# A change to a kernel

A Trainium2 kernel in raw Bass. Each change is traced through the code before it is run; then its result is given, and at the end why.

## The inputs

From the reference program:

~~~python
kernel_name = 'mk_cond_resid_d1_seqx_r2_45fdf4'
_drawn_inputs = setup_inputs
def setup_inputs(seed: int=0):
    np.random.seed(seed)
    _w = jnp.asarray
    def _rec_inputs():
        import jax
        import jax.numpy as jnp
        _rk = jax.random.key(seed)
        x = -0.000125 + 0.9999 * jax.random.normal(jax.random.fold_in(_rk, 1), (32, 512, 512), jnp.float32)
        _lenS = 512 - jax.random.randint(jax.random.fold_in(_rk, 7), (32,), 0, max(1, 512 // 4) + 1, jnp.int32)
        _lenS2 = 512 - jax.random.randint(jax.random.fold_in(_rk, 8), (32,), 0, max(1, 512 // 4) + 1, jnp.int32)
        cond_1024 = -0.00493535 + 1.00056 * jax.random.normal(jax.random.fold_in(_rk, 11), (32, 512), jnp.float32)
        return (x, cond_1024)
    x, cond_1024 = _rec_inputs()
    def _L0_cond_setup():
        import jax, jax.numpy as jnp
        import numpy as np
        import math
        N, T, D, H = (64, 256, 512, 512)
        key = jax.random.key(seed)
        k1, k2, k3, k4 = jax.random.split(key, 4)
        x = jax.random.normal(k1, (N, T, D), dtype=jnp.float32)
        h0 = jax.random.normal(k2, (N, H), dtype=jnp.float32)
        Wx = jax.random.normal(k3, (D, 4 * H), dtype=jnp.float32) / math.sqrt(D)
        Wh = jax.random.normal(k4, (H, 4 * H), dtype=jnp.float32) / math.sqrt(H)
        b = jnp.zeros((4 * H,), dtype=jnp.float32)
        return {'x': x, 'h0': h0, 'Wx': Wx, 'Wh': Wh, 'b': b}
    _L0_cond_all = _L0_cond_setup()
    _L0_cond_in = {k: v for k, v in _L0_cond_all.items() if k in ('Wx', 'Wh', 'b')}
    del _L0_cond_all
    return {'x': x, 'cond_1024': cond_1024, 'L0_cond_Wx': _L0_cond_in['Wx'], 'L0_cond_Wh': _L0_cond_in['Wh'], 'L0_cond_b': _L0_cond_in['b']}
def setup_inputs(seed=0):
    import zlib
    import numpy as np
    out = dict(_drawn_inputs(seed))
    spreads = {'L0_cond_b': (0.0, 0.1)}
    factors = {}
    for name, (base, spread) in spreads.items():
        noise = np.random.default_rng([zlib.crc32(name.encode()), seed]).standard_normal(out[name].shape)
        drawn = base * np.exp(spread * noise) if base else spread * noise
        out[name] = jnp.asarray(drawn.astype(out[name].dtype))
    for name, factor in factors.items():
        out[name] = (out[name] * factor).astype(out[name].dtype)
    return out
~~~

## The kernel

This version passes the check below.

~~~python
from contextlib import ExitStack
import concourse.bass as bass
from concourse import mybir
ALU = mybir.AluOpType
ACT = mybir.ActivationFunctionType
F32 = mybir.dt.float32
F16 = mybir.dt.float16
P = 128
GATES = 4
WSCALE = 64.0
CHUNK = 16
SLOTS = 4
HEAD = 8
def lstm_residual(nc, x, h0, w_x, w_h, bias, out):
    N, T, D = x.shape
    H = h0.shape[1]
    J = D // P
    assert D == H and J * N == P and w_x.shape[1] == GATES * H
    G = GATES * P
    RING = CHUNK * SLOTS
    assert T % RING == 0 and T >= 2 * RING
    CHUNKS = T // CHUNK
    UNSCALE = 1.0 / WSCALE
    x_v = [x[:, :, j * P:(j + 1) * P] for j in range(J)]
    out_v = [out[:, :, j * P:(j + 1) * P] for j in range(J)]
    w_v = [w[k * P:(k + 1) * P, :] for w in (w_x, w_h) for k in range(J)]
    with ExitStack() as ctx:
        def sb(name, shape, dt):
            return ctx.enter_context(nc.sbuf_tensor(name, shape, dt))
        def psum(name, shape, dt):
            return ctx.enter_context(nc.psum_tensor(name, shape, dt))
        def sem(name):
            return ctx.enter_context(nc.semaphore(name))
        w_hi = sb("w_hi", [P, 2, J, J, G], F16)
        w_lo = sb("w_lo", [P, 2, J, J, G], F16)
        w_raw = sb("w_raw", [P, 2 * J, GATES * H], F32)
        bias_raw = sb("bias_raw", [P, G], F32)
        bias_sc = sb("bias_sc", [P, G], F32)
        ident = sb("ident", [P, P], F16)
        x_ring = sb("x_ring", [P, RING * P], F32)
        h0_raw = sb("h0_raw", [P, P], F32)
        x_parts = sb("x_parts", [P, 2, 2, P], F16)
        xT = sb("xT", [P, 2, 2, P], F16)
        h_hi = sb("h_hi", [P, P], F16)
        h_lo = sb("h_lo", [P, P], F16)
        h_full = sb("h_full", [P, P], F32)
        hT_hi = sb("hT_hi", [P, P], F16)
        hT_lo = sb("hT_lo", [P, P], F16)
        i_f = sb("i_f", [P, 2 * P], F32)
        o_gate = sb("o_gate", [P, P], F32)
        g_c = sb("g_c", [P, 2 * P], F32)
        prods = sb("prods", [P, 2 * P], F32)
        tanh_c = sb("tanh_c", [P, P], F32)
        gates = [psum(f"gates{p}", [P, G], F32) for p in range(2)]
        xT_ps = [psum(f"xT_ps{p}", [P, 2 * P], F16) for p in range(2)]
        hT_hi_ps = psum("hT_hi_ps", [P, P], F16)
        hT_lo_ps = psum("hT_lo_ps", [P, P], F16)
        w_loaded = [sem(f"w_loaded{n}") for n in range(2 * J)]
        small_loaded = sem("small_loaded")
        ident_zeroed = sem("ident_zeroed")
        ident_ready = sem("ident_ready")
        w_hi_ready = sem("w_hi_ready")
        w_lo_ready = sem("w_lo_ready")
        bias_ready = sem("bias_ready")
        banks_open = sem("banks_open")
        c_zeroed = sem("c_zeroed")
        x_loaded = sem("x_loaded")
        out_stored = sem("out_stored")
        x_hi_ready = sem("x_hi_ready")
        x_lo_ready = sem("x_lo_ready")
        xT_in_psum = sem("xT_in_psum")
        xT_ready = sem("xT_ready")
        seeded = sem("seeded")
        gates_ready = sem("gates_ready")
        ifg_ready = sem("ifg_ready")
        o_ready = sem("o_ready")
        prods_ready = sem("prods_ready")
        c_ready = sem("c_ready")
        tanh_c_ready = sem("tanh_c_ready")
        h_hi_ready = sem("h_hi_ready")
        h_full_ready = sem("h_full_ready")
        h_lo_ready = sem("h_lo_ready")
        hT_hi_in_psum = sem("hT_hi_in_psum")
        hT_lo_in_psum = sem("hT_lo_in_psum")
        hT_hi_ready = sem("hT_hi_ready")
        hT_lo_ready = sem("hT_lo_ready")
        out_ready = sem("out_ready")
        block = ctx.enter_context(nc.Block())
        @block.sync
        def _(sp):
            def load(slot, t0):
                for j in range(J):
                    dst = x_ring[j * N:(j + 1) * N, slot * CHUNK * P:(slot + 1) * CHUNK * P]
                    sp.dma_start(dst.rearrange("n (t f) -> n t f", f=P),
                                 x_v[j][:, bass.ds(t0, CHUNK), :]).then_inc(x_loaded, 16)
            def store(slot, t0):
                for j in range(J):
                    src = x_ring[j * N:(j + 1) * N, slot * CHUNK * P:(slot + 1) * CHUNK * P]
                    sp.dma_start(out_v[j][:, bass.ds(t0, CHUNK), :],
                                 src.rearrange("n (t f) -> n t f", f=P)).then_inc(out_stored, 16)
            load(0, 0)
            for k in range(J):
                sp.dma_start(w_raw[:, k, :], w_v[k]).then_inc(w_loaded[k], 16)
            for k in range(J, 2 * J):
                sp.dma_start(w_raw[:, k, :], w_v[k]).then_inc(w_loaded[k], 16)
            for c in range(1, SLOTS - 1):
                sp.wait_ge(x_loaded, 16 * J * c)
                load(c, c * CHUNK)
            def turn(c, slot, stores_before, loads_ahead):
                if loads_ahead:
                    if stores_before:
                        sp.wait_ge(out_stored, c * (16 * J))
                    sp.wait_ge(x_loaded, (c + (SLOTS - 1)) * (16 * J))
                    load((slot + SLOTS - 1) % SLOTS, (c + (SLOTS - 1)) * CHUNK)
                sp.wait_ge(out_ready, (c + 1) * CHUNK)
                store(slot, c * CHUNK)
            for c in range(SLOTS):
                turn(c, c, c > 0, True)
            with sp.Fori(1, CHUNKS // SLOTS - 1) as r:
                for slot in range(SLOTS):
                    turn(r * SLOTS + slot, slot, True, True)
            for slot in range(SLOTS):
                turn(CHUNKS - SLOTS + slot, slot, True, slot == 0)
            sp.wait_ge(out_stored, CHUNKS * 16 * J)
        @block.gpsimd
        def _(pool):
            for j in range(J):
                src = bias.rearrange("(o g f) -> o g f", o=1, g=GATES)[:, :, j * P:(j + 1) * P]
                pool.dma_start(bias_raw[j * N:(j + 1) * N, :].rearrange("n (g f) -> n g f", g=GATES),
                               src.broadcast_to([N, GATES, P])).then_inc(small_loaded, 16)
                pool.dma_start(h0_raw[j * N:(j + 1) * N, :],
                               h0[:, j * P:(j + 1) * P]).then_inc(small_loaded, 16)
            nc.gpsimd.memset(ident[:, :], 0.0).then_inc(ident_zeroed, 1)
            pool.wait_ge(ident_zeroed, 1)
            nc.gpsimd.affine_select(out=ident[:, :], in_=ident[:, :], compare_op=ALU.not_equal, fill=1.0,
                                    base=0, pattern=[[-1, P]], channel_multiplier=1).then_inc(ident_ready, 1)
        @block.tensor
        def _(pe):
            def pack(t_parity, part, k, stationary, w, last=False):
                for j in range(J):
                    mm = nc.tensor.matmul(gates[t_parity][j * N:(j + 1) * N, :],
                                          stationary[:, k * N:(k + 1) * N], w[:, part, k, j, :],
                                          start=False, stop=last, skip_group_check=True)
                return mm
            def x_packs(parity):
                x_hi, x_lo = xT[:, parity, 0, :], xT[:, parity, 1, :]
                return ([(x_hi, w_hi, k) for k in range(J)] + [(x_hi, w_lo, k) for k in range(J)]
                        + [(x_lo, w_hi, k) for k in range(J)])
            def x_project(parity, some):
                for stationary, w, k in x_packs(parity)[some]:
                    pack(parity, 0, k, stationary, w)
            def transpose_x(t, parity):
                pe.wait_ge(x_lo_ready, t + 1)
                nc.tensor.transpose(xT_ps[parity][:, 0:P], x_parts[:, parity, 0, :], ident[:, :])
                nc.tensor.transpose(xT_ps[parity][:, P:2 * P], x_parts[:, parity, 1, :],
                                    ident[:, :]).then_inc(xT_in_psum, 1)
            def transpose_h(ready, part, to, done, count):
                pe.wait_ge(ready, count)
                nc.tensor.transpose(to[:, :], part[:, :], ident[:, :]).then_inc(done, 1)
            def step(t, parity, more=True):
                pe.wait_ge(hT_hi_ready, t + 1)
                for k in range(J):
                    pack(parity, 1, k, hT_hi, w_hi)
                if more:
                    transpose_x(t + 1, 1 - parity)
                for k in range(J):
                    pack(parity, 1, k, hT_hi, w_lo)
                pe.wait_ge(hT_lo_ready, t + 1)
                for k in range(J):
                    mm = pack(parity, 1, k, hT_lo, w_hi, last=(k == J - 1))
                mm.then_inc(gates_ready, 1)
                if more:
                    pe.wait_ge(seeded, t + 2)
                    pe.wait_ge(xT_ready, t + 2)
                    x_project(1 - parity, slice(0, HEAD))
                    transpose_h(h_hi_ready, h_hi, hT_hi_ps, hT_hi_in_psum, t + 2)
                    x_project(1 - parity, slice(HEAD, None))
                    transpose_h(h_lo_ready, h_lo, hT_lo_ps, hT_lo_in_psum, t + 2)
            pe.wait_ge(ident_ready, 1)
            transpose_x(0, 0)
            transpose_h(h_hi_ready, h_hi, hT_hi_ps, hT_hi_in_psum, 1)
            transpose_h(h_lo_ready, h_lo, hT_lo_ps, hT_lo_in_psum, 1)
            pe.wait_ge(w_hi_ready, 1)
            for p in range(2):
                mm = nc.tensor.matmul(gates[p][:, :], ident[:, :], w_hi[:, 0, 0, 0, :], start=True, stop=True)
            mm.then_inc(banks_open, 1)
            pe.wait_ge(seeded, 1)
            pe.wait_ge(xT_ready, 1)
            pe.wait_ge(w_lo_ready, J)
            x_project(0, slice(0, None))
            pe.wait_ge(w_lo_ready, 2 * J)
            with pe.Fori(0, T - 2, 2) as t:
                step(t, 0)
                step(t + 1, 1)
            step(T - 2, 0)
            step(T - 1, 1, more=False)
        @block.scalar
        def _(act):
            def seed(parity):
                nc.scalar.activation(gates[parity][:, :], bias_sc[:, :], ACT.Copy).then_inc(seeded, 1)
            def evacuate_x(t, parity):
                act.wait_ge(xT_in_psum, t + 1)
                nc.scalar.activation(xT[:, parity, :, :].rearrange("p a b -> p (a b)"), xT_ps[parity][:, :],
                                     ACT.Copy).then_inc(xT_ready, 1)
            def evacuate_h(count):
                act.wait_ge(hT_hi_in_psum, count)
                nc.scalar.activation(hT_hi[:, :], hT_hi_ps[:, :], ACT.Copy).then_inc(hT_hi_ready, 1)
            def step(t, parity, more=True, seeds=True):
                if more:
                    evacuate_x(t + 1, 1 - parity)
                act.wait_ge(gates_ready, t + 1)
                bank = gates[parity]
                nc.scalar.activation(g_c[:, 0:P], bank[:, 3 * P:4 * P], ACT.Tanh, scale=UNSCALE)
                nc.scalar.activation(i_f[:, :], bank[:, 0:2 * P], ACT.Sigmoid,
                                     scale=UNSCALE).then_inc(ifg_ready, 1)
                nc.scalar.activation(o_gate[:, :], bank[:, 2 * P:3 * P], ACT.Sigmoid,
                                     scale=UNSCALE).then_inc(o_ready, 1)
                act.wait_ge(c_ready, t + 1)
                nc.scalar.activation(tanh_c[:, :], g_c[:, P:2 * P], ACT.Tanh).then_inc(tanh_c_ready, 1)
                if more:
                    evacuate_h(t + 2)
                if seeds:
                    seed(parity)
            act.preload_act_table_set("sigmoid_and_others")
            for n in range(2 * J):
                act.wait_ge(w_loaded[n], 16)
                src = w_raw[:, n, :].rearrange("p (g j f) -> p j g f", g=GATES, j=J)
                dst = w_hi[:, n // J, n % J, :, :].rearrange("p j (g f) -> p j g f", g=GATES)
                for j in range(J):
                    a = nc.scalar.activation(dst[:, j, :, :], src[:, j, :, :], ACT.Copy, scale=WSCALE)
                a.then_inc(w_hi_ready, 1)
                if n == J - 1:
                    act.wait_ge(small_loaded, 2 * 16 * J)
                    nc.scalar.activation(bias_sc[:, :], bias_raw[:, :], ACT.Copy,
                                         scale=WSCALE).then_inc(bias_ready, 1)
                    act.wait_ge(bias_ready, 1)
                    act.wait_ge(banks_open, 1)
                    seed(0)
                    seed(1)
                    evacuate_x(0, 0)
            evacuate_h(1)
            with act.Fori(0, T - 2, 2) as t:
                step(t, 0)
                step(t + 1, 1)
            step(T - 2, 0, seeds=False)
            step(T - 1, 1, more=False, seeds=False)
        @block.vector
        def _(dve):
            def split_x(t, parity):
                at = x_ring[:, bass.ds((t % RING) * P, P)]
                nc.vector.tensor_copy(x_parts[:, parity, 0, :], at).then_inc(x_hi_ready, 1)
                dve.wait_ge(x_hi_ready, t + 1)
                nc.vector.tensor_tensor(x_parts[:, parity, 1, :], at, x_parts[:, parity, 0, :],
                                        ALU.subtract).then_inc(x_lo_ready, 1)
            def evacuate_h(count):
                dve.wait_ge(hT_lo_in_psum, count)
                nc.vector.tensor_copy(hT_lo[:, :], hT_lo_ps[:, :]).then_inc(hT_lo_ready, 1)
            def step(t, parity, split_chunk=None, more=True, split=True):
                dve.wait_ge(ifg_ready, t + 1)
                nc.vector.tensor_tensor(prods[:, :], i_f[:, :], g_c[:, :], ALU.mult).then_inc(prods_ready, 1)
                dve.wait_ge(prods_ready, t + 1)
                nc.vector.tensor_tensor(g_c[:, P:2 * P], prods[:, 0:P], prods[:, P:2 * P],
                                        ALU.add).then_inc(c_ready, 1)
                dve.wait_ge(o_ready, t + 1)
                dve.wait_ge(tanh_c_ready, t + 1)
                if more:
                    nc.vector.tensor_tensor(h_hi[:, :], o_gate[:, :], tanh_c[:, :],
                                            ALU.mult).then_inc(h_hi_ready, 1)
                nc.vector.tensor_tensor(h_full[:, :], o_gate[:, :], tanh_c[:, :],
                                        ALU.mult).then_inc(h_full_ready, 1)
                dve.wait_ge(h_full_ready, t + 1)
                if more:
                    dve.wait_ge(h_hi_ready, t + 2)
                    nc.vector.tensor_tensor(h_lo[:, :], h_full[:, :], h_hi[:, :],
                                            ALU.subtract).then_inc(h_lo_ready, 1)
                    evacuate_h(t + 2)
                if split:
                    split_x(t + 2, parity)
                at = x_ring[:, bass.ds((t % RING) * P, P)]
                nc.vector.tensor_tensor(at, at, h_full[:, :], ALU.add).then_inc(out_ready, 1)
            nc.vector.memset(g_c[:, P:2 * P], 0.0).then_inc(c_zeroed, 1)
            dve.wait_ge(x_loaded, 16 * J)
            split_x(0, 0)
            split_x(1, 1)
            dve.wait_ge(small_loaded, 2 * 16 * J)
            nc.vector.tensor_copy(h_hi[:, :], h0_raw[:, :]).then_inc(h_hi_ready, 1)
            dve.wait_ge(h_hi_ready, 1)
            nc.vector.tensor_tensor(h_lo[:, :], h0_raw[:, :], h_hi[:, :], ALU.subtract).then_inc(h_lo_ready, 1)
            evacuate_h(1)
            for n in range(2 * J):
                dve.wait_ge(w_hi_ready, n + 1)
                src = w_raw[:, n, :].rearrange("p (g j f) -> p j g f", g=GATES, j=J)
                hi = w_hi[:, n // J, n % J, :, :].rearrange("p j (g f) -> p j g f", g=GATES)
                lo = w_lo[:, n // J, n % J, :, :].rearrange("p j (g f) -> p j g f", g=GATES)
                for j in range(J):
                    s = nc.vector.scalar_tensor_tensor(out=lo[:, j, :, :], in0=src[:, j, :, :], scalar=WSCALE,
                                                       in1=hi[:, j, :, :], op0=ALU.mult, op1=ALU.subtract)
                s.then_inc(w_lo_ready, 1)
            dve.wait_ge(c_zeroed, 1)
            with dve.Fori(0, T - CHUNK, CHUNK) as t0:
                with dve.Fori(0, CHUNK - 2, 2) as s:
                    step(t0 + s, 0)
                    step(t0 + s + 1, 1)
                dve.wait_ge(x_loaded, (t0 + 2 * CHUNK) * J)
                step(t0 + CHUNK - 2, 0)
                step(t0 + CHUNK - 1, 1)
            with dve.Fori(T - CHUNK, T - 2, 2) as t:
                step(t, 0)
                step(t + 1, 1)
            step(T - 2, 0, split=False)
            step(T - 1, 1, more=False, split=False)
_INS = ['x', 'cond_1024', 'L0_cond_Wx', 'L0_cond_Wh', 'L0_cond_b']
def kernel(**inputs):
    import numpy as _np
    import concourse.bacc as _bacc
    from concourse import mybir as _mybir
    from concourse.bass_utils import run_bass_kernel_spmd as _run
    nc = _bacc.Bacc("TRN2", target_bir_lowering=False, num_devices=1)
    arrays, args = {}, []
    for name in _INS:
        a = _np.ascontiguousarray(inputs[name])
        arrays[f"in_{name}_dram"] = a
        args.append(nc.dram_tensor(f"in_{name}_dram", a.shape, _mybir.dt.from_np(a.dtype), kind="ExternalInput").ap())
    o = nc.dram_tensor("out_0_dram", inputs['x'].shape, _mybir.dt.float32, kind="ExternalOutput").ap()
    lstm_residual(nc, *args, o)
    r = _run(nc, [arrays], core_ids=[0])
    return r.results[0]["out_0_dram"]
~~~

## The check

Each version is built for the chip and then run in the instruction-level simulator with its race detector on. The run must end, and the outputs must be finite and agree with the reference within bounds. A version can fail by a data race, a semaphore race, a deadlock, NaN or inf, wrong values, a read of memory that it has not written, or a refusal by the build. The simulator fills memory that was never written with NaN and refuses most reads of bytes that still belong to an earlier tile. The race detector takes semaphore waits and drains, with what follows from them, as order. Queue order serves between TensorE's matmuls and transposes, except in the row-tile case below; on another engine it does not order a compute instruction's write after an earlier compute instruction's read, whatever the distance. It also counts as data races, when nothing orders them, two engines on one PSUM bank and 32-partition quadrant, reads included; two matmuls from different row tiles of one tiling mode into one bank and quadrant; and two Pool instructions in which different Q7 cores both read or both write the same 16 partitions, the cores being counted from each operand's start partition. A wait on an engine's compute instruction covers its earlier compute instructions. Most reads of SBUF or PSUM bytes last written under another tensor's name are refused, padding included.

## Change 1, to the kernel above

~~~diff
--- before.py
+++ after.py
@@ -8,18 +8,26 @@
 P = 128
 GATES = 4
 WSCALE = 64.0
-CHUNK = 16
+BODY = 8
 SLOTS = 4
-HEAD = 8
+ITEM_AHEAD = 6
+XT_AHEAD = 10
+SPLIT_AHEAD = 11
+HEAD = 10
 def lstm_residual(nc, x, h0, w_x, w_h, bias, out):
     N, T, D = x.shape
     H = h0.shape[1]
     J = D // P
     assert D == H and J * N == P and w_x.shape[1] == GATES * H
     G = GATES * P
-    RING = CHUNK * SLOTS
-    assert T % RING == 0 and T >= 2 * RING
-    CHUNKS = T // CHUNK
+    GROUP = P // N
+    assert GROUP == J and BODY == 2 * GROUP
+    RING = BODY * SLOTS
+    CHUNKS = T // BODY
+    TAIL = 2 * BODY
+    assert T % BODY == 0 and T >= 2 * RING and SPLIT_AHEAD < TAIL
+    X_DMA = 16 * J
+    MOVE_DMA = 16 * GROUP
     UNSCALE = 1.0 / WSCALE
     x_v = [x[:, :, j * P:(j + 1) * P] for j in range(J)]
     out_v = [out[:, :, j * P:(j + 1) * P] for j in range(J)]
@@ -33,14 +41,16 @@
             return ctx.enter_context(nc.semaphore(name))
         w_hi = sb("w_hi", [P, 2, J, J, G], F16)
         w_lo = sb("w_lo", [P, 2, J, J, G], F16)
-        w_raw = sb("w_raw", [P, 2 * J, GATES * H], F32)
-        bias_raw = sb("bias_raw", [P, G], F32)
-        bias_sc = sb("bias_sc", [P, G], F32)
+        w_raw = sb("w_raw", [P, J, GATES * H], F32)
+        bias_raw = sb("bias_raw", [P, J, G], F32)
+        bias_sc = sb("bias_sc", [P, J, G], F32)
         ident = sb("ident", [P, P], F16)
         x_ring = sb("x_ring", [P, RING * P], F32)
         h0_raw = sb("h0_raw", [P, P], F32)
         x_parts = sb("x_parts", [P, 2, 2, P], F16)
-        xT = sb("xT", [P, 2, 2, P], F16)
+        xT = sb("xT", [P, 2, 2, J, GROUP, N], F16)
+        xw_stage = sb("xw_stage", [P, 2, G], F32)
+        xw = sb("xw", [P, 2, GROUP, G], F32)
         h_hi = sb("h_hi", [P, P], F16)
         h_lo = sb("h_lo", [P, P], F16)
         h_full = sb("h_full", [P, P], F32)
@@ -52,11 +62,13 @@
         prods = sb("prods", [P, 2 * P], F32)
         tanh_c = sb("tanh_c", [P, P], F32)
         gates = [psum(f"gates{p}", [P, G], F32) for p in range(2)]
+        xw_ps = [psum(f"xw_ps{p}", [P, G], F32) for p in range(2)]
         xT_ps = [psum(f"xT_ps{p}", [P, 2 * P], F16) for p in range(2)]
         hT_hi_ps = psum("hT_hi_ps", [P, P], F16)
         hT_lo_ps = psum("hT_lo_ps", [P, P], F16)
         w_loaded = [sem(f"w_loaded{n}") for n in range(2 * J)]
-        small_loaded = sem("small_loaded")
+        bias_loaded = sem("bias_loaded")
+        h0_loaded = sem("h0_loaded")
         ident_zeroed = sem("ident_zeroed")
         ident_ready = sem("ident_ready")
         w_hi_ready = sem("w_hi_ready")
@@ -70,6 +82,9 @@
         x_lo_ready = sem("x_lo_ready")
         xT_in_psum = sem("xT_in_psum")
         xT_ready = sem("xT_ready")
+        xw_in_psum = sem("xw_in_psum")
+        xw_staged = sem("xw_staged")
+        xw_moved = [sem(f"xw_moved{p}") for p in range(2)]
         seeded = sem("seeded")
         gates_ready = sem("gates_ready")
         ifg_ready = sem("ifg_ready")
@@ -86,130 +101,166 @@
         hT_lo_ready = sem("hT_lo_ready")
         out_ready = sem("out_ready")
         block = ctx.enter_context(nc.Block())
+        def steps(eng, step):
+            with eng.Fori(0, T - TAIL, BODY) as t0:
+                for s in range(BODY):
+                    step(t0 + s, s, TAIL)
+            for t in range(T - TAIL, T):
+                step(t, t % BODY, T - 1 - t)
         @block.sync
         def _(sp):
-            def load(slot, t0):
-                for j in range(J):
-                    dst = x_ring[j * N:(j + 1) * N, slot * CHUNK * P:(slot + 1) * CHUNK * P]
-                    sp.dma_start(dst.rearrange("n (t f) -> n t f", f=P),
-                                 x_v[j][:, bass.ds(t0, CHUNK), :]).then_inc(x_loaded, 16)
-            def store(slot, t0):
-                for j in range(J):
-                    src = x_ring[j * N:(j + 1) * N, slot * CHUNK * P:(slot + 1) * CHUNK * P]
-                    sp.dma_start(out_v[j][:, bass.ds(t0, CHUNK), :],
-                                 src.rearrange("n (t f) -> n t f", f=P)).then_inc(out_stored, 16)
+            def in_ring(j, slot):
+                rows = x_ring[j * N:(j + 1) * N, bass.ds(slot * (BODY * P), BODY * P)]
+                return rows.rearrange("n (t f) -> n t f", f=P)
+            def load(c, slot):
+                for j in range(J):
+                    sp.dma_start(in_ring(j, slot), x_v[j][:, bass.ds(c * BODY, BODY), :]).then_inc(x_loaded, 16)
+            def store(c, slot):
+                for j in range(J):
+                    sp.dma_start(out_v[j][:, bass.ds(c * BODY, BODY), :], in_ring(j, slot)).then_inc(out_stored, 16)
+            def move(m, m8):
+                j, group = m8 % GROUP, m8 // GROUP
+                sp.wait_ge(xw_staged, m + 1)
+                for r in range(GROUP):
+                    sp.dma_start(xw[j * N:(j + 1) * N, group, r, :],
+                                 xw_stage[r * N:(r + 1) * N, m8 % 2, :]).then_inc(xw_moved[m8 % 2], 16)
+            def chunk(c, first=False, moves=BODY, loads=True):
+                slot = (c + (SLOTS - 1)) % SLOTS
+                if not isinstance(c, int):
+                    slot = sp.snap(slot, min_val=0, max_val=SLOTS - 1)
+                for s in range(BODY):
+                    if s < moves:
+                        move(c * BODY + s + ITEM_AHEAD, (s + ITEM_AHEAD) % BODY)
+                    if s == 3 and not first:
+                        sp.wait_ge(out_ready, c * BODY)
+                        store(c - 1, slot)
+                    if s == 6 and loads:
+                        if not first:
+                            sp.wait_ge(out_stored, c * X_DMA)
+                        sp.wait_ge(x_loaded, (c + (SLOTS - 1)) * X_DMA)
+                        load(c + (SLOTS - 1), slot)
             load(0, 0)
             for k in range(J):
                 sp.dma_start(w_raw[:, k, :], w_v[k]).then_inc(w_loaded[k], 16)
-            for k in range(J, 2 * J):
-                sp.dma_start(w_raw[:, k, :], w_v[k]).then_inc(w_loaded[k], 16)
-            for c in range(1, SLOTS - 1):
-                sp.wait_ge(x_loaded, 16 * J * c)
-                load(c, c * CHUNK)
-            def turn(c, slot, stores_before, loads_ahead):
-                if loads_ahead:
-                    if stores_before:
-                        sp.wait_ge(out_stored, c * (16 * J))
-                    sp.wait_ge(x_loaded, (c + (SLOTS - 1)) * (16 * J))
-                    load((slot + SLOTS - 1) % SLOTS, (c + (SLOTS - 1)) * CHUNK)
-                sp.wait_ge(out_ready, (c + 1) * CHUNK)
-                store(slot, c * CHUNK)
-            for c in range(SLOTS):
-                turn(c, c, c > 0, True)
-            with sp.Fori(1, CHUNKS // SLOTS - 1) as r:
-                for slot in range(SLOTS):
-                    turn(r * SLOTS + slot, slot, True, True)
-            for slot in range(SLOTS):
-                turn(CHUNKS - SLOTS + slot, slot, True, slot == 0)
-            sp.wait_ge(out_stored, CHUNKS * 16 * J)
+            sp.wait_ge(x_loaded, X_DMA)
+            load(1, 1)
+            for k in range(J):
+                sp.wait_ge(w_lo_ready, k + 1)
+                sp.dma_start(w_raw[:, k, :], w_v[J + k]).then_inc(w_loaded[J + k], 16)
+            sp.wait_ge(x_loaded, 2 * X_DMA)
+            load(2, 2)
+            for m in range(ITEM_AHEAD):
+                move(m, m)
+            chunk(0, first=True)
+            with sp.Fori(1, CHUNKS - (SLOTS - 1)) as c:
+                chunk(c)
+            for c in range(CHUNKS - (SLOTS - 1), CHUNKS - 1):
+                chunk(c, loads=False)
+            chunk(CHUNKS - 1, moves=BODY - ITEM_AHEAD, loads=False)
+            sp.wait_ge(out_ready, T)
+            store(CHUNKS - 1, (CHUNKS - 1) % SLOTS)
+            sp.wait_ge(out_stored, CHUNKS * X_DMA)
         @block.gpsimd
         def _(pool):
             for j in range(J):
+                pool.dma_start(h0_raw[j * N:(j + 1) * N, :], h0[:, j * P:(j + 1) * P]).then_inc(h0_loaded, 16)
+            for j in range(J):
                 src = bias.rearrange("(o g f) -> o g f", o=1, g=GATES)[:, :, j * P:(j + 1) * P]
-                pool.dma_start(bias_raw[j * N:(j + 1) * N, :].rearrange("n (g f) -> n g f", g=GATES),
-                               src.broadcast_to([N, GATES, P])).then_inc(small_loaded, 16)
-                pool.dma_start(h0_raw[j * N:(j + 1) * N, :],
-                               h0[:, j * P:(j + 1) * P]).then_inc(small_loaded, 16)
+                pool.dma_start(bias_raw[:, j, :].rearrange("p (g f) -> p g f", g=GATES),
+                               src.broadcast_to([P, GATES, P])).then_inc(bias_loaded, 16)
             nc.gpsimd.memset(ident[:, :], 0.0).then_inc(ident_zeroed, 1)
             pool.wait_ge(ident_zeroed, 1)
             nc.gpsimd.affine_select(out=ident[:, :], in_=ident[:, :], compare_op=ALU.not_equal, fill=1.0,
                                     base=0, pattern=[[-1, P]], channel_multiplier=1).then_inc(ident_ready, 1)
         @block.tensor
         def _(pe):
-            def pack(t_parity, part, k, stationary, w, last=False):
-                for j in range(J):
-                    mm = nc.tensor.matmul(gates[t_parity][j * N:(j + 1) * N, :],
-                                          stationary[:, k * N:(k + 1) * N], w[:, part, k, j, :],
-                                          start=False, stop=last, skip_group_check=True)
+            def recur(parity, k, stationary, w, last=False):
+                for j in range(J):
+                    mm = nc.tensor.matmul(gates[parity][j * N:(j + 1) * N, :], stationary[:, k * N:(k + 1) * N],
+                                          w[:, 1, k, j, :], start=False, stop=last, skip_group_check=True)
                 return mm
-            def x_packs(parity):
-                x_hi, x_lo = xT[:, parity, 0, :], xT[:, parity, 1, :]
-                return ([(x_hi, w_hi, k) for k in range(J)] + [(x_hi, w_lo, k) for k in range(J)]
-                        + [(x_lo, w_hi, k) for k in range(J)])
-            def x_project(parity, some):
-                for stationary, w, k in x_packs(parity)[some]:
-                    pack(parity, 0, k, stationary, w)
-            def transpose_x(t, parity):
+            def project(m8, some):
+                j, group = m8 % GROUP, m8 // GROUP
+                products = [(k, 0, w_hi) for k in range(J)] + [(k, 0, w_lo) for k in range(J)] \
+                    + [(k, 1, w_hi) for k in range(J)]
+                for n in range(len(products))[some]:
+                    k, part, w = products[n]
+                    mm = nc.tensor.matmul(xw_ps[m8 % 2][:, :],
+                                          xT[:, group, part, k, :, :].rearrange("f r n -> f (r n)"),
+                                          w[:, 0, k, j, :], start=(n == 0), stop=(n == len(products) - 1))
+                return mm
+            def transpose_x(t, s):
                 pe.wait_ge(x_lo_ready, t + 1)
-                nc.tensor.transpose(xT_ps[parity][:, 0:P], x_parts[:, parity, 0, :], ident[:, :])
-                nc.tensor.transpose(xT_ps[parity][:, P:2 * P], x_parts[:, parity, 1, :],
-                                    ident[:, :]).then_inc(xT_in_psum, 1)
+                to = xT_ps[s % 2]
+                nc.tensor.transpose(to[:, 0:P], x_parts[:, s % 2, 0, :], ident[:, :])
+                nc.tensor.transpose(to[:, P:2 * P], x_parts[:, s % 2, 1, :], ident[:, :]).then_inc(xT_in_psum, 1)
             def transpose_h(ready, part, to, done, count):
                 pe.wait_ge(ready, count)
                 nc.tensor.transpose(to[:, :], part[:, :], ident[:, :]).then_inc(done, 1)
-            def step(t, parity, more=True):
-                pe.wait_ge(hT_hi_ready, t + 1)
+            def step(t, s, left):
+                now = t + 1 if isinstance(t, int) else pe.snap(t + 1)
+                pe.wait_ge(seeded, now)
+                pe.wait_ge(hT_hi_ready, now)
                 for k in range(J):
-                    pack(parity, 1, k, hT_hi, w_hi)
-                if more:
-                    transpose_x(t + 1, 1 - parity)
+                    recur(s % 2, k, hT_hi, w_hi)
                 for k in range(J):
-                    pack(parity, 1, k, hT_hi, w_lo)
-                pe.wait_ge(hT_lo_ready, t + 1)
+                    recur(s % 2, k, hT_hi, w_lo)
+                pe.wait_ge(hT_lo_ready, now)
                 for k in range(J):
-                    mm = pack(parity, 1, k, hT_lo, w_hi, last=(k == J - 1))
+                    mm = recur(s % 2, k, hT_lo, w_hi, last=(k == J - 1))
                 mm.then_inc(gates_ready, 1)
-                if more:
-                    pe.wait_ge(seeded, t + 2)
-                    pe.wait_ge(xT_ready, t + 2)
-                    x_project(1 - parity, slice(0, HEAD))
+                m8 = (s + ITEM_AHEAD) % BODY
+                if left >= XT_AHEAD:
+                    transpose_x(t + XT_AHEAD, s + XT_AHEAD)
+                if left >= ITEM_AHEAD:
+                    if m8 % GROUP == 0:
+                        pe.wait_ge(xT_ready, t + (ITEM_AHEAD + GROUP))
+                    project(m8, slice(0, HEAD))
+                if left:
                     transpose_h(h_hi_ready, h_hi, hT_hi_ps, hT_hi_in_psum, t + 2)
-                    x_project(1 - parity, slice(HEAD, None))
+                if left >= ITEM_AHEAD:
+                    project(m8, slice(HEAD, None)).then_inc(xw_in_psum, 1)
+                if left:
                     transpose_h(h_lo_ready, h_lo, hT_lo_ps, hT_lo_in_psum, t + 2)
             pe.wait_ge(ident_ready, 1)
-            transpose_x(0, 0)
             transpose_h(h_hi_ready, h_hi, hT_hi_ps, hT_hi_in_psum, 1)
             transpose_h(h_lo_ready, h_lo, hT_lo_ps, hT_lo_in_psum, 1)
+            for t in range(XT_AHEAD):
+                if t >= 2:
+                    pe.wait_ge(xT_ready, t - 1)
+                transpose_x(t, t)
             pe.wait_ge(w_hi_ready, 1)
             for p in range(2):
                 mm = nc.tensor.matmul(gates[p][:, :], ident[:, :], w_hi[:, 0, 0, 0, :], start=True, stop=True)
             mm.then_inc(banks_open, 1)
-            pe.wait_ge(seeded, 1)
-            pe.wait_ge(xT_ready, 1)
             pe.wait_ge(w_lo_ready, J)
-            x_project(0, slice(0, None))
+            for m in range(ITEM_AHEAD):
+                if m % GROUP == 0:
+                    pe.wait_ge(xT_ready, min(m + GROUP, XT_AHEAD))
+                if m >= 2:
+                    pe.wait_ge(xw_staged, m - 1)
+                project(m, slice(None)).then_inc(xw_in_psum, 1)
             pe.wait_ge(w_lo_ready, 2 * J)
-            with pe.Fori(0, T - 2, 2) as t:
-                step(t, 0)
-                step(t + 1, 1)
-            step(T - 2, 0)
-            step(T - 1, 1, more=False)
+            steps(pe, step)
         @block.scalar
         def _(act):
-            def seed(parity):
-                nc.scalar.activation(gates[parity][:, :], bias_sc[:, :], ACT.Copy).then_inc(seeded, 1)
-            def evacuate_x(t, parity):
+            def seed(t, s):
+                if s % GROUP == 0:
+                    for p in range(2):
+                        act.wait_ge(xw_moved[p], (t + GROUP) * (MOVE_DMA // 2))
+                nc.scalar.activation(gates[s % 2][:, :], xw[:, s // GROUP, s % GROUP, :],
+                                     ACT.Copy).then_inc(seeded, 1)
+            def evacuate_x(t, s):
                 act.wait_ge(xT_in_psum, t + 1)
-                nc.scalar.activation(xT[:, parity, :, :].rearrange("p a b -> p (a b)"), xT_ps[parity][:, :],
+                nc.scalar.activation(xT[:, s // GROUP, :, :, s % GROUP, :],
+                                     xT_ps[s % 2][:, :].rearrange("f (a j n) -> f a j n", a=2, j=J),
                                      ACT.Copy).then_inc(xT_ready, 1)
             def evacuate_h(count):
                 act.wait_ge(hT_hi_in_psum, count)
                 nc.scalar.activation(hT_hi[:, :], hT_hi_ps[:, :], ACT.Copy).then_inc(hT_hi_ready, 1)
-            def step(t, parity, more=True, seeds=True):
-                if more:
-                    evacuate_x(t + 1, 1 - parity)
+            def step(t, s, left):
                 act.wait_ge(gates_ready, t + 1)
-                bank = gates[parity]
+                bank = gates[s % 2]
                 nc.scalar.activation(g_c[:, 0:P], bank[:, 3 * P:4 * P], ACT.Tanh, scale=UNSCALE)
                 nc.scalar.activation(i_f[:, :], bank[:, 0:2 * P], ACT.Sigmoid,
                                      scale=UNSCALE).then_inc(ifg_ready, 1)
@@ -217,45 +268,54 @@
                                      scale=UNSCALE).then_inc(o_ready, 1)
                 act.wait_ge(c_ready, t + 1)
                 nc.scalar.activation(tanh_c[:, :], g_c[:, P:2 * P], ACT.Tanh).then_inc(tanh_c_ready, 1)
-                if more:
+                if left:
                     evacuate_h(t + 2)
-                if seeds:
-                    seed(parity)
-            act.preload_act_table_set("sigmoid_and_others")
-            for n in range(2 * J):
+                if left >= 2:
+                    seed(t + 2, (s + 2) % BODY)
+                if left >= XT_AHEAD:
+                    evacuate_x(t + XT_AHEAD, (s + XT_AHEAD) % BODY)
+            def split_hi(n):
                 act.wait_ge(w_loaded[n], 16)
-                src = w_raw[:, n, :].rearrange("p (g j f) -> p j g f", g=GATES, j=J)
+                src = w_raw[:, n % J, :].rearrange("p (g j f) -> p j g f", g=GATES, j=J)
                 dst = w_hi[:, n // J, n % J, :, :].rearrange("p j (g f) -> p j g f", g=GATES)
                 for j in range(J):
                     a = nc.scalar.activation(dst[:, j, :, :], src[:, j, :, :], ACT.Copy, scale=WSCALE)
                 a.then_inc(w_hi_ready, 1)
-                if n == J - 1:
-                    act.wait_ge(small_loaded, 2 * 16 * J)
-                    nc.scalar.activation(bias_sc[:, :], bias_raw[:, :], ACT.Copy,
-                                         scale=WSCALE).then_inc(bias_ready, 1)
-                    act.wait_ge(bias_ready, 1)
-                    act.wait_ge(banks_open, 1)
-                    seed(0)
-                    seed(1)
-                    evacuate_x(0, 0)
+            act.preload_act_table_set("sigmoid_and_others")
             evacuate_h(1)
-            with act.Fori(0, T - 2, 2) as t:
-                step(t, 0)
-                step(t + 1, 1)
-            step(T - 2, 0, seeds=False)
-            step(T - 1, 1, more=False, seeds=False)
+            for t in range(BODY):
+                evacuate_x(t, t)
+            for n in range(J):
+                split_hi(n)
+            act.wait_ge(bias_loaded, 16 * J)
+            nc.scalar.activation(bias_sc[:, :, :], bias_raw[:, :, :], ACT.Copy, scale=WSCALE).then_inc(bias_ready, 1)
+            for t in range(BODY, XT_AHEAD):
+                evacuate_x(t, t % BODY)
+            for n in range(J, 2 * J):
+                split_hi(n)
+            act.wait_ge(banks_open, 1)
+            seed(0, 0)
+            seed(1, 1)
+            steps(act, step)
         @block.vector
         def _(dve):
-            def split_x(t, parity):
-                at = x_ring[:, bass.ds((t % RING) * P, P)]
-                nc.vector.tensor_copy(x_parts[:, parity, 0, :], at).then_inc(x_hi_ready, 1)
+            def in_ring(t):
+                return x_ring[:, bass.ds((t % RING) * P, P)]
+            def split_x(t, s):
+                nc.vector.tensor_copy(x_parts[:, s % 2, 0, :], in_ring(t)).then_inc(x_hi_ready, 1)
                 dve.wait_ge(x_hi_ready, t + 1)
-                nc.vector.tensor_tensor(x_parts[:, parity, 1, :], at, x_parts[:, parity, 0, :],
+                nc.vector.tensor_tensor(x_parts[:, s % 2, 1, :], in_ring(t), x_parts[:, s % 2, 0, :],
                                         ALU.subtract).then_inc(x_lo_ready, 1)
+            def stage(m, m8):
+                dve.wait_ge(xw_in_psum, m + 1)
+                if not isinstance(m, int) or m >= 2:
+                    dve.wait_ge(xw_moved[m8 % 2], (m - m8 % 2) * (MOVE_DMA // 2))
+                nc.vector.tensor_tensor(xw_stage[:, m8 % 2, :], xw_ps[m8 % 2][:, :], bias_sc[:, m8 % GROUP, :],
+                                        ALU.add).then_inc(xw_staged, 1)
             def evacuate_h(count):
                 dve.wait_ge(hT_lo_in_psum, count)
                 nc.vector.tensor_copy(hT_lo[:, :], hT_lo_ps[:, :]).then_inc(hT_lo_ready, 1)
-            def step(t, parity, split_chunk=None, more=True, split=True):
+            def step(t, s, left):
                 dve.wait_ge(ifg_ready, t + 1)
                 nc.vector.tensor_tensor(prods[:, :], i_f[:, :], g_c[:, :], ALU.mult).then_inc(prods_ready, 1)
                 dve.wait_ge(prods_ready, t + 1)
@@ -263,52 +323,58 @@
                                         ALU.add).then_inc(c_ready, 1)
                 dve.wait_ge(o_ready, t + 1)
                 dve.wait_ge(tanh_c_ready, t + 1)
-                if more:
+                if left:
                     nc.vector.tensor_tensor(h_hi[:, :], o_gate[:, :], tanh_c[:, :],
                                             ALU.mult).then_inc(h_hi_ready, 1)
                 nc.vector.tensor_tensor(h_full[:, :], o_gate[:, :], tanh_c[:, :],
                                         ALU.mult).then_inc(h_full_ready, 1)
                 dve.wait_ge(h_full_ready, t + 1)
-                if more:
+                if left:
                     dve.wait_ge(h_hi_ready, t + 2)
                     nc.vector.tensor_tensor(h_lo[:, :], h_full[:, :], h_hi[:, :],
                                             ALU.subtract).then_inc(h_lo_ready, 1)
                     evacuate_h(t + 2)
-                if split:
-                    split_x(t + 2, parity)
-                at = x_ring[:, bass.ds((t % RING) * P, P)]
-                nc.vector.tensor_tensor(at, at, h_full[:, :], ALU.add).then_inc(out_ready, 1)
+                if left >= ITEM_AHEAD:
+                    stage(t + ITEM_AHEAD, (s + ITEM_AHEAD) % BODY)
+                if left >= SPLIT_AHEAD:
+                    if (s + SPLIT_AHEAD) % BODY == 0:
+                        dve.wait_ge(x_loaded, (t + (SPLIT_AHEAD + BODY)) * (X_DMA // BODY))
+                    split_x(t + SPLIT_AHEAD, s + SPLIT_AHEAD)
+                nc.vector.tensor_tensor(in_ring(t), in_ring(t), h_full[:, :], ALU.add).then_inc(out_ready, 1)
+            def split_lo(n):
+                dve.wait_ge(w_hi_ready, n + 1)
+                src = w_raw[:, n % J, :].rearrange("p (g j f) -> p j g f", g=GATES, j=J)
+                hi = w_hi[:, n // J, n % J, :, :].rearrange("p j (g f) -> p j g f", g=GATES)
+                lo = w_lo[:, n // J, n % J, :, :].rearrange("p j (g f) -> p j g f", g=GATES)
+                for j in range(J):
+                    v = nc.vector.scalar_tensor_tensor(out=lo[:, j, :, :], in0=src[:, j, :, :], scalar=WSCALE,
+                                                       in1=hi[:, j, :, :], op0=ALU.mult, op1=ALU.subtract)
+                v.then_inc(w_lo_ready, 1)
+            def split_prologue(t):
+                if t >= 2:
+                    dve.wait_ge(xT_in_psum, t - 1)
+                split_x(t, t)
             nc.vector.memset(g_c[:, P:2 * P], 0.0).then_inc(c_zeroed, 1)
-            dve.wait_ge(x_loaded, 16 * J)
-            split_x(0, 0)
-            split_x(1, 1)
-            dve.wait_ge(small_loaded, 2 * 16 * J)
+            dve.wait_ge(h0_loaded, 16 * J)
             nc.vector.tensor_copy(h_hi[:, :], h0_raw[:, :]).then_inc(h_hi_ready, 1)
             dve.wait_ge(h_hi_ready, 1)
             nc.vector.tensor_tensor(h_lo[:, :], h0_raw[:, :], h_hi[:, :], ALU.subtract).then_inc(h_lo_ready, 1)
             evacuate_h(1)
-            for n in range(2 * J):
-                dve.wait_ge(w_hi_ready, n + 1)
-                src = w_raw[:, n, :].rearrange("p (g j f) -> p j g f", g=GATES, j=J)
-                hi = w_hi[:, n // J, n % J, :, :].rearrange("p j (g f) -> p j g f", g=GATES)
-                lo = w_lo[:, n // J, n % J, :, :].rearrange("p j (g f) -> p j g f", g=GATES)
-                for j in range(J):
-                    s = nc.vector.scalar_tensor_tensor(out=lo[:, j, :, :], in0=src[:, j, :, :], scalar=WSCALE,
-                                                       in1=hi[:, j, :, :], op0=ALU.mult, op1=ALU.subtract)
-                s.then_inc(w_lo_ready, 1)
+            dve.wait_ge(x_loaded, X_DMA)
+            for t in range(BODY):
+                split_prologue(t)
+            for n in range(J):
+                split_lo(n)
+            dve.wait_ge(x_loaded, 2 * X_DMA)
+            for t in range(BODY, SPLIT_AHEAD):
+                split_prologue(t)
+            dve.wait_ge(bias_ready, 1)
+            for m in range(ITEM_AHEAD):
+                stage(m, m)
+                if m < J:
+                    split_lo(J + m)
             dve.wait_ge(c_zeroed, 1)
-            with dve.Fori(0, T - CHUNK, CHUNK) as t0:
-                with dve.Fori(0, CHUNK - 2, 2) as s:
-                    step(t0 + s, 0)
-                    step(t0 + s + 1, 1)
-                dve.wait_ge(x_loaded, (t0 + 2 * CHUNK) * J)
-                step(t0 + CHUNK - 2, 0)
-                step(t0 + CHUNK - 1, 1)
-            with dve.Fori(T - CHUNK, T - 2, 2) as t:
-                step(t, 0)
-                step(t + 1, 1)
-            step(T - 2, 0, split=False)
-            step(T - 1, 1, more=False, split=False)
+            steps(dve, step)
 _INS = ['x', 'cond_1024', 'L0_cond_Wx', 'L0_cond_Wh', 'L0_cond_b']
 def kernel(**inputs):
     import numpy as _np
~~~

### Trace

1. Hunks in diff order.
- Constants: chunk 16 becomes `BODY = 8`; `ITEM_AHEAD = 6`, `XT_AHEAD = 10`, `SPLIT_AHEAD = 11`, `HEAD = 10`. With N=32, T=512 and J=4: GROUP=4, RING=32, CHUNKS=64, TAIL=16.
- SBUF: `w_raw` halves and is reused; `bias_raw` and `bias_sc` gain J; `xT` becomes [P,2,2,4,4,32]; `xw_stage` and `xw` are new.
- PSUM: `xw_ps` adds two tensors.
- Semaphores: `bias_loaded`, `h0_loaded`, `xw_in_psum`, `xw_staged` and two `xw_moved`.
- Sync: moves, chunks of 8, second half of the weights loaded behind `w_lo_ready`.
- Pool: bias broadcast to all partitions.
- PE: `project` into `xw_ps`, x transposes 10 ahead, recurrence on seeded `gates`.
- ACT: seeds from `xw`, evacuations into grouped `xT`, new prologue.
- DVE: `stage`, splits 11 ahead, new prologue.

2. Space. PSUM has two `gates` and two `xw_ps` tensors at 2 KiB each, two `xT_ps`, and two hT tensors. At one bank each that makes 8, which is exactly what exists. SBUF sits near 160 KB per partition, well below the limit.

3. Is `w_raw` reused too early? Sync waits `w_lo_ready, k + 1` before loading half two into slot k. DVE `split_lo(k)` itself waited `w_hi_ready` k+1, so both the ACT and the DVE readers of slot k are finished. Closed by `sp.wait_ge(w_lo_ready, k + 1)`.

4. Does the prologue deadlock? DVE splits x 0..7, then runs `split_lo(0..3)`, then splits 8..10. ACT evacuates 0..7, runs `split_hi(0..3)` and the bias, then evacuates 8 and 9. PE transposes 8 and 9 once `x_lo_ready` reaches 9 and 10. Sync issues `load(1, 1)` before its `w_lo_ready` waits, so chunk 1 arrives. Stage 0 needs project 0, which needs `w_lo_ready` 4; that is already given. No cycle appears.

5. Staging counts. MOVE_DMA=64, half of it 32. Stage 2 waits `xw_moved[0]` for 2*32=64, one move. Stage 3 waits (3-1)*32=64 on parity 1. Stage 4 waits 128, moves 0 and 2. Seed 0 waits 4*32=128 on each parity, which is items 0..3. Item 4's move follows stage 4, which already waited 128, so no foreign increment can fill a count. The semaphore use is sound. `x_loaded` is also waited to its full value before each next load.

6. Layout of `xw`. Item m handles column block j=m%4 for four timesteps. The output rows are (r n), and the move sends rows r*32.. to `xw[j*N.., group, r]`. Seed t reads `xw[:, s // GROUP, s % GROUP, :]`, rows (j n). This matches the row order of `gates`, and `bias_sc[:, j]` is added to the right block.

7. Steady-state `xT_ps` and `x_parts`. At PE step t, transpose t+10 overwrites the bank read by evacuation t+8. That evacuation is in ACT step t-2, before the `hT_hi_ready` t+1 that PE waited on. At DVE step t, split t+11 overwrites parts read by transpose t+9 in PE step t-1, and `hT_lo_in_psum` t+2 covers it. Both close.

8. Steady-state `xT`. `evacuate_x(t+10)` writes `xT[:, s // GROUP, :, :, s % GROUP, :]` with s=(t+10)%8. Timestep 12 is written in ACT step 2, into group 1 row 0. The readers of the old group 1 (timesteps 4..7) are items 4..7; item 7 runs in PE step 1. The evacuation waits `xT_in_psum` 13, raised in PE step 2 after item 7. Ordered. The last such write, timestep 511 in step 501, has the same relation.

9. Prologue `xT`. Does the same relation hold for timesteps 8 and 9? ACT runs
`for t in range(BODY, XT_AHEAD): evacuate_x(t, t % BODY)`.
For t=8, s=0, so the write goes to `xT[:, 0, :, :, 0, :]`; for t=9 it goes to group 0, row 1. Those bytes hold timesteps 0 and 1. Their readers are `project(0..3)`, where group = m8//4 = 0 and the stationary operand is `xT[:, group, part, k, :, :]`, all four rows.

10. Who orders those writes after the reads? PE's program is `for t in range(XT_AHEAD): ... transpose_x(t, t)`, so transposes 8 and 9 precede every projection. ACT's evacuation 8 waits `xT_in_psum` 9, raised by transpose 8, which says nothing of `project(0)`. ACT's other waits before it are `w_loaded[0..3]` and `bias_loaded`, neither tied to a projection. The write is therefore not held behind the reads.

11. Could the writes be ordered before the reads? `project(0)` waits `xT_ready` for min(4,10)=4, then `min(8,10)`=8 at m=4. Evacuation 8 raises the count to 9 and evacuation 9 to 10. PE's other waits are `xT_ready` 8 before transpose 9, `w_hi_ready` 1, `w_lo_ready` 4, and `xw_staged` from m=2. `w_lo_ready` 4 depends on `split_hi(3)`, which ACT issues before evacuation 8. So `project(0)` and evacuation 8 are concurrent. `stage(0)` does wait `bias_ready`, but ACT issues that before evacuation 8 too, so even `xw_staged` gives items 2 and 3 no order against it. The suspicion stands as a data race on `xT` between ACT and PE.

12. Consequence in values. Even if the write always won, items 0..3 would project timesteps 8 and 9 in place of 0 and 1, and steps 0 and 1 would be wrong. Only the lucky order gives right values; the race exists either way.

13. Remaining places. `xw` group reuse: item m=4q is staged in DVE step 4q-6 after `ifg_ready` of that step, which covers ACT's seed of timestep 4q-5 from the step before. Ring stores wait `out_ready, c * BODY`, and loads wait `out_stored, c * X_DMA`. These close.

14. Weighing. The build meets no clear refusal and no deadlock shows. The unordered prologue pair is present on every schedule: ACT's evacuations 8 and 9 into `xT` group 0 against PE's projections 0..3. The race detector should report it before values are compared; wrong values rank second. The forecast is a data race.

Verdict before the run: it fails with a data race (chance of passing: 4 in 100).

### Result

The version failed with a data race.

~~~text
RaceCondition: Single-core race (core 0)
READ(xT) without proper synchronization with prior op WRITE(xT) which is Activation instruction #27, but this READ is only synchronized with Activation instructions through #25.
Prior Instruction I-2216 : ACT Activation wait:S[xT_in_psum]>=9 out=[dt.float16@xT_set:[[2048, 128], [128, 8], [1, 32]]] in=[dt.float16@xT_ps0_set:[[256, 128], [1, 256]], 0, 1, 0] func=ActivationFunctionType.Copy  update:S[xT_ready]++1
Current Instruction I-475 :  PE Matmult wait:S[xT_ready]>=4 out=[dt.float32@xw_ps0_set:[[512, 128], [1, 512]]] in=[dt.float16@w_hi_set:[[16384, 128], [1, 512]], dt.float16@xT_set:[[2048, 128], [1, 128]]] start_tensor_calc=True stop_tensor_calc=False tile_size=(128, 128) tile_position=(0, 0) 
~~~

## Trying a fix

Steps 9 to 11 found this fault. The prior WRITE, Activation with `xT_in_psum`>=9, is evacuation 8; the current READ, PE Matmult with `xT_ready`>=4, is `project(0)`. A repair holds evacuations 8 and 9 behind projection 3. The same slip exists on `xw_ps0`: step 0 projects item 6 without waiting for `stage(4)`.

~~~diff
--- before.py
+++ after.py
@@ -242,4 +242,5 @@
                 project(m, slice(None)).then_inc(xw_in_psum, 1)
             pe.wait_ge(w_lo_ready, 2 * J)
+            pe.wait_ge(xw_staged, ITEM_AHEAD)
             steps(pe, step)
         @block.scalar
@@ -290,8 +291,9 @@
             act.wait_ge(bias_loaded, 16 * J)
             nc.scalar.activation(bias_sc[:, :, :], bias_raw[:, :, :], ACT.Copy, scale=WSCALE).then_inc(bias_ready, 1)
+            for n in range(J, 2 * J):
+                split_hi(n)
+            act.wait_ge(xw_in_psum, GROUP)
             for t in range(BODY, XT_AHEAD):
                 evacuate_x(t, t % BODY)
-            for n in range(J, 2 * J):
-                split_hi(n)
             act.wait_ge(banks_open, 1)
             seed(0, 0)
~~~

`xw_in_psum` 4 ends the reads of group 0. A wait before `split_hi(4)` would deadlock: projection 3 needs `stage(1)`, behind `split_lo(4)`; the move avoids that. Nothing in the prologue needs `xT_ready` above 8, and `seeded` 1 still covers both evacuations before transpose 10. `xw_staged` 6 needs only moves 0 to 3 and projections 0 to 5, so it completes. The register-held ring slots and another hidden fault remain the main risk. Chance of passing: 85 in 100.

The patched version passed the check.

The run confirms the patched version under the race detector; it was not run on a chip. The patch cures the fault and gives up only prologue overlap. The wait on `xw_staged` was not tested alone; `xw_staged` 5 would cover item 6. The forecast's "needs only moves 0 to 3 and projections 0 to 5" is false: the stages also need `bias_ready`, `xT_in_psum` 9 and, through `split_lo(7)`, `w_hi_ready` 8.

## Why change 1 failed

The check's rule decides: a read and a write of the same bytes on two engines need an order between them. The Trainium skill's architecture overview says that engines run in parallel and synchronize only through semaphores. The first kernel had `transpose_x` behind the projections that read the older `xT` half.

A chip is harmed too: `project(3)` follows `split_lo(4)`, hence `w_hi_ready` 5, raised after both evacuations. By the code it always reads timesteps 8 and 9 (not run).

The trace in hindsight. Steps 9 to 11 decided it, and the cause is the reported one.
- Step 10, "ACT's other waits before it are `w_loaded[0..3]` and `bias_loaded`": `hT_hi_in_psum` 1 and `xT_in_psum` 1 to 8 also precede it; none follows a projection.
- Step 11, "PE's other waits are": the list leaves out `ident_ready`, `h_hi_ready`, `h_lo_ready`, `x_lo_ready` 1 to 10 and `xT_ready` 1 to 7; none of them follows evacuation 8.
- Step 11, "gives items 2 and 3 no order against it": true for item 2. Item 3 waits for `stage(1)`, behind `split_lo(4)` and `w_hi_ready` 5, so it follows both writes.
- Step 12, "Only the lucky order gives right values": no order does, because of item 3.
- Step 13, "Remaining places": it passes over `xw_ps[0]`. `x_lo_ready` 11 comes before the stages and `seeded` 1 rests on items 0 to 3, so nothing held item 6 behind `stage(4)`. No run reported this pair.
- Step 14, unordered "against PE's projections 0..3": only 0..2 are unordered.

The first result settles the race with `project(0)`. The wrong values remain not run; the patched version removes their cause.

To carry over. When a ring buffer is filled further ahead in a prologue than its depth (ten timesteps into eight rows here), check that the signal which permits each wrapped write is raised after the last read of the old rows. Follow each reader's waits through the other engines too, since one may be ordered after the overwrite. Check the first steady steps as well: they reuse what the prologue filled.
